# A change to a kernel

A Trainium2 kernel in raw Bass. Each change is traced through the code before it is run; then its result is given, and at the end why.

## The inputs

The reference program's inputs, by name, type and shape:

~~~text
L0_attn_x: float32 [2, 4096, 256]
L0_attn_W_in: float32 [256, 1024]
L0_attn_b_in: float32 [1024]
L0_attn_conv_w: float32 [512, 1, 4]
L0_attn_conv_b: float32 [512]
L0_attn_W_x: float32 [512, 32]
L0_attn_b_x: float32 [32]
L0_attn_W_dt: float32 [512, 512]
L0_attn_b_dt: float32 [512]
L0_attn_A_log: float32 [512, 16]
L0_attn_D: float32 [512]
L0_attn_W_out: float32 [512, 256]
L0_attn_b_out: float32 [256]
L0_ffn_w1_w: float32 [1024, 256]
L0_ffn_w1_s: float32 [1024]
L0_ffn_w2_w: float32 [1024, 256]
L0_ffn_w2_s: float32 [1024]
L0_ffn_h1_w: float32 [1024, 1024]
L0_ffn_h1_s: float32 [1024]
L0_ffn_h2_w: float32 [1024, 1024]
L0_ffn_h2_s: float32 [1024]
L0_ffn_w3_w: float32 [256, 1024]
L0_ffn_w3_s: float32 [256]
~~~

## The kernel

This version passes the check below. Parts that the changes do not touch are left out, as marked.

~~~python
from contextlib import ExitStack
import concourse.bass as bass
from concourse import mybir
F32 = mybir.dt.float32
F32R = mybir.dt.float32r
ALU = mybir.AluOpType
ACT = mybir.ActivationFunctionType
P = 128
T = 512
TB = T // P
LN_EPS = 1e-5
EXP_LN = "natural_log_exp_and_others"
def mamba_block(nc, w, x, x1, b_scratch):
    NBATCH, SEQ, DM = x.shape
    DI, NS = w["A_log"].shape
    NTAP = w["conv_w"].shape[2]
    G = DI // P
    KM = DM // P
    Q = 4
    NQ = NS // Q
    STEPS = NQ * G
    S = SEQ // T
    NPROJ = 2 * G
    NFRONT = KM + NPROJ + 1 + G
    FB = 3
    DVE_HALVES = (1, 2, 4, 5, 6, 8, 11, 13)
    POOL_HALVES = ()
    HALVES = tuple(sorted(DVE_HALVES + POOL_HALVES))
    PROJ_STEPS = (1, 2, 5, 6)
    TAP_STEP = 3
    CONV_STEP = 4
    SILU_STEP = 8
    B_STEP = 9
    DT_STEP = 11
    Y_GROUPS = 2
    OUT_STEPS = (3, 4)
    RES_STEPS = (4, 5)
    NORM_STEP = 7
    ROOT_STEP = 8
    SCALE_STEP = 9
    X_STEP = 10
    assert NBATCH == 2 and NFRONT % FB == 0 and STEPS == 16 and len(HALVES) % 2 == 0 and NPROJ == 2 * len(PROJ_STEPS)
    ctx = ExitStack()
    with ctx:
        def sb(name, shape, dt=F32):
            return ctx.enter_context(nc.sbuf_tensor(name, shape, dt))
        def sem(name):
            return ctx.enter_context(nc.semaphore(name))
        w_in = sb("w_in", [P, KM, 2 * DI])
        w_dt = sb("w_dt", [P, G, DI])
        w_b = sb("w_b", [P, G, NS])
        w_out = sb("w_out", [P, G, DM])
        b_in = sb("b_in", [P, NPROJ])
        conv_w = sb("conv_w", [P, G, NTAP])
        conv_b = sb("conv_b", [P, G])
        b_dt = sb("b_dt", [P, G])
        d_skip = sb("d_skip", [P, G])
        b_b = sb("b_b", [NS, 1])
        b_out = sb("b_out", [P, DM])
        a_log = sb("a_log", [P, G, NS])
        a_neg = sb("a_neg", [P, G, NS])
        ident = sb("ident", [P, P])
        x_tok = sb("x_tok", [P, 2, TB, DM])
        xT = sb("xT", [P, KM, T])
        xh_pad = sb("xh_pad", [P, G, NTAP - 1 + T])
        carry = sb("carry", [P, 2, G, NTAP - 1])
        u = sb("u", [P, 2, G, T])
        zs = sb("zs", [P, 2, G, T])
        dt_raw = sb("dt_raw", [P, T])
        dt_exp = sb("dt_exp", [P, T])
        dt_ln = sb("dt_ln", [P, T])
        dt_tmp = sb("dt_tmp", [P, T])
        delta = sb("delta", [P, 2, G, T])
        du = sb("du", [P, 2, G, T])
        b_rows = xT[0:NS, 0, :]
        b_all = sb("b_all", [P, NS, T])
        decay = sb("decay", [P, 2, Q, T])
        drive = sb("drive", [P, 2, Q, T])
        h = sb("h", [P, 2, Q, T])
        pairs = sb("pairs", [P, 2, Q // 2, T])
        state = sb("state", [P, 2, G, NS])
        r = sb("r", [P, TB, DM])
        stats = sb("stats", [P, TB, 6])
        mv = sb("mv", [P, TB, 2])
        rs = sb("rs", [P, 4, TB])
        ysum = [ctx.enter_context(nc.psum_tensor(f"ysum{g}", [P, T], F32)) for g in range(G)]
        front = [ctx.enter_context(nc.psum_tensor(f"front{i}", [P, T], F32)) for i in range(FB)]
        attn = ctx.enter_context(nc.psum_tensor("attn", [P, 2, DM], F32))
        weights_in = sem("weights_in")
        ident_zero = sem("ident_zero")
        ident_ready = sem("ident_ready")
        a_ready = sem("a_ready")
        a_exp = sem("a_exp")
        x_loaded = [sem(f"x_loaded{b}") for b in range(2)]
        front_full = sem("front_full")
        front_evac = sem("front_evac")
        first_tap = sem("first_tap")
        conv_done = sem("conv_done")
        carried = sem("carried")
        gates = sem("gates")
        act_chain = sem("act_chain")
        dve_chain = sem("dve_chain")
        delta_done = sem("delta_done")
        du_done = sem("du_done")
        b_stored = sem("b_stored")
        b_loaded = [sem(f"b_loaded{q}") for q in range(NQ)]
        decay_done = sem("decay_done")
        drive_done = sem("drive_done")
        scanned = sem("scanned")
        saved = sem("saved")
        h_summed = sem("h_summed")
        dve_halved = sem("dve_halved")
        pool_halved = sem("pool_halved")
        y_done = sem("y_done")
        y_evac = sem("y_evac")
        attn_full = sem("attn_full")
        x_used = sem("x_used")
        residual = sem("residual")
        rs_ln = sem("rs_ln")
        var_ready = sem("var_ready")
        x1_ready = sem("x1_ready")
        x1_stored = sem("x1_stored")
        sp_passed = sem("sp_passed")
        dve_passed = sem("dve_passed")
        SOFT = 4
        block = ctx.enter_context(nc.Block())
        weight_loads = [
            (w_in[:], w["W_in"].rearrange("(k p) n -> p k n", p=P)),
            (w_dt[:], w["W_dt"].rearrange("(k p) n -> p k n", p=P)),
            (w_b[:], w["W_x"].rearrange("(k p) n -> p k n", p=P)[:, :, NS:2 * NS]),
            (w_out[:], w["W_out"].rearrange("(k p) n -> p k n", p=P)),
            (b_in[:], w["b_in"].rearrange("(k p) -> p k", p=P)),
            (conv_w[:], w["conv_w"].rearrange("(k p) o t -> p k (o t)", p=P)),
            (conv_b[:], w["conv_b"].rearrange("(k p) -> p k", p=P)),
            (b_dt[:], w["b_dt"].rearrange("(k p) -> p k", p=P)),
            (d_skip[:], w["D"].rearrange("(k p) -> p k", p=P)),
            (b_b[:], w["b_x"].rearrange("(n o) -> n o", o=1)[NS:2 * NS, :]),
            (b_out[:], w["b_out"].rearrange("(o n) -> o n", o=1).broadcast_to([P, DM])),
            (a_log[:], w["A_log"].rearrange("(k p) n -> p k n", p=P)),
        ]
        WEIGHTS = 16 * len(weight_loads)
        def for_tiles(eng, body):
            for b in range(2):
                body(0, b)
            with eng.Fori(1, S - 1) as s:
                for b in range(2):
                    body(s, b)
            for b in range(2):
                body(S - 1, b)
        def is_first(s, b):
            return isinstance(s, int) and s == 0 and b == 0
        def wait_halved(eng, n, i):
            steps, halved = (DVE_HALVES, dve_halved) if i in DVE_HALVES else (POOL_HALVES, pool_halved)
            wait(eng, halved, len(steps) * n + steps.index(i) + 1)
        def wait_pair_slot(eng, n, i):
            j = HALVES.index(i) - 2
            before, tile = (HALVES[j], n) if j >= 0 else (HALVES[j + len(HALVES)], n - 1)
            wait(eng, h_summed, STEPS * tile + before + 1)
        def halve(eng, i):
            slot = HALVES.index(i) % 2
            return eng.tensor_tensor(pairs[:, slot], h[:, i % 2, 0:Q // 2, :], h[:, i % 2, Q // 2:Q, :], ALU.add)
        def is_last(s, b):
            return isinstance(s, int) and s == S - 1 and b == 1
        def wait(eng, semaphore, value):
            if not (isinstance(value, int) and value <= 0):
                eng.wait_ge(semaphore, value)
        @block.sync
        def _(sp):
            for dst, src in weight_loads:
                sp.dma_start(dst, src, allow_slow_non_contiguous=True).then_inc(weights_in, 16)
            def load_x(s, b):
                sp.dma_start(x_tok[:, b], x[b, bass.ds(s * T, T), :].rearrange("(c p) d -> p c d", p=P)
                             ).then_inc(x_loaded[b], 16)
            def move_b(n, between=lambda: None):
                for q in range(NQ):
                    wait(sp, b_loaded[q], 16 * n)
                wait(sp, front_evac, NFRONT * n + KM + NPROJ + 1)
                sp.dma_start(b_scratch, b_rows).then_inc(b_stored, 16)
                wait(sp, b_stored, 16 * n + 16)
                sp.sem_inc(sp_passed, 1)
                for q in range(NQ):
                    if q == NQ - 1:
                        between()
                    wait(sp, drive_done, 2 * (STEPS * (n - 1) + (q + 1) * G))
                    sp.dma_start(b_all[:, q * Q:(q + 1) * Q, :],
                                 b_scratch[q * Q:(q + 1) * Q, :].rearrange("(o n) t -> o n t", o=1)
                                 .broadcast_to([P, Q, T])).then_inc(b_loaded[q], 16)
            def store_x1(s, b, n):
                wait(sp, x1_ready, TB * n + TB)
                sp.sem_inc(sp_passed, 1)
                sp.dma_start(x1[b, bass.ds(s * T, T), :].rearrange("(c p) d -> p c d", p=P), r[:]
                             ).then_inc(x1_stored, 16)
            load_x(0, 0)
            load_x(0, 1)
            move_b(0)
            def tile(s, b):
                n = 2 * s + b
                if not is_first(s, b):
                    store_x1(s if b == 1 else s - 1, 1 - b, n - 1)
                if is_last(s, b):
                    return
                def next_x():
                    if not (isinstance(s, int) and s == S - 1):
                        wait(sp, x_used, n + 1)
                        sp.sem_inc(sp_passed, 1)
                        load_x(s + 1, b)
                move_b(n + 1, next_x)
            for_tiles(sp, tile)
            store_x1(S - 1, 1, 2 * S - 1)
            sp.wait_ge(x1_stored, 16 * 2 * S)
        @block.gpsimd
        def _(pool):
            nc.gpsimd.memset(ident[:], 0.0).then_inc(ident_zero, 1)
            pool.wait_ge(ident_zero, 1)
            nc.gpsimd.affine_select(out=ident[:], in_=ident[:], compare_op=ALU.not_equal, fill=1.0,
                                    base=0, pattern=[[-1, P]], channel_multiplier=1).then_inc(ident_ready, 1)
            def tile(s, b):
                n = 2 * s + b
                for q in range(NQ):
                    pool.wait_ge(b_loaded[q], 16 * n + 16)
                    for g in range(G):
                        i = q * G + g
                        if q == 0:
                            pool.wait_ge(du_done, G * n + g + 1)
                        for k in range(0, Q, 2):
                            wait(pool, scanned, Q * (STEPS * n + i - 2) + k + 2)
                            nc.gpsimd.tensor_tensor(
                                drive[:, i % 2, k:k + 2], b_all[:, q * Q + k:q * Q + k + 2, :],
                                du[:, b, g:g + 1, :].broadcast_to([P, 2, T]), ALU.mult
                            ).then_inc(drive_done, 1)
            for_tiles(pool, tile)
        @block.scalar
        def _(act):
            act.wait_ge(weights_in, WEIGHTS)
            act.preload_act_table_set(EXP_LN)
            nc.scalar.activation(a_neg[:], a_log[:], ACT.Exp).then_inc(a_exp, 1)
            def evacuate(n, i, dst, bias=None):
                act.wait_ge(front_full, NFRONT * n + i + 1)
                rows = dst.shape[0]
                if bias is None:
                    nc.scalar.copy(dst, front[i % FB][:rows, :]).then_inc(front_evac, 1)
                else:
                    nc.scalar.activation(dst, front[i % FB][:rows, :], ACT.Identity, bias=bias
                                         ).then_inc(front_evac, 1)
            def front_part(n, b, i, half):
                if i == 0:
                    wait(act, b_stored, 16 * n)
                    evacuate(n, half, xT[:, half, :])
                elif i in PROJ_STEPS:
                    first = 2 * PROJ_STEPS.index(i)
                    if first == G:
                        wait(act, attn_full, 2 * (n - 1))
                    j = first + half
                    if j < G:
                        if j == 0:
                            wait(act, conv_done, G * n)
                        evacuate(n, KM + j, xh_pad[:, j, NTAP - 1:], b_in[:, j:j + 1])
                    else:
                        evacuate(n, KM + j, zs[:, b, j - G, :], b_in[:, j:j + 1])
                elif i in (TAP_STEP, TAP_STEP + 1):
                    g = 2 * (i - TAP_STEP) + half
                    act.wait_ge(front_evac, NFRONT * n + KM + g + 1)
                    act.wait_ge(carried, 2 * n + 2)
                    wait(act, y_done, G * (n - 1))
                    nc.scalar.activation(u[:, b, g, :], xh_pad[:, g, 0:T], ACT.Identity,
                                         bias=conv_b[:, g:g + 1], scale=conv_w[:, g, 0:1]
                                         ).then_inc(first_tap, 1)
                elif i == SILU_STEP and half == 1:
                    act.wait_ge(front_evac, NFRONT * n + KM + NPROJ)
                    nc.scalar.activation(zs[:, b], zs[:, b], ACT.Silu).then_inc(gates, 1)
                    act.wait_ge(conv_done, G * n + G)
                    nc.scalar.activation(u[:, b], u[:, b], ACT.Silu).then_inc(gates, 1)
                    act.preload_act_table_set(EXP_LN)
                elif i == B_STEP and half == 1:
                    evacuate(n, KM + NPROJ, b_rows, b_b[:])
                elif DT_STEP <= i < DT_STEP + G and half == 1:
                    g = i - DT_STEP
                    wait(act, delta_done, G * n + g)
                    evacuate(n, KM + NPROJ + 1 + g, dt_raw[:], b_dt[:, g:g + 1])
                    act.wait_ge(front_evac, NFRONT * n + KM + NPROJ + 2 + g)
                    link = SOFT * (G * n + g)
                    nc.scalar.activation(dt_ln[:], dt_raw[:], ACT.Abs).then_inc(act_chain, 1)
                    act.wait_ge(act_chain, link + 1)
                    nc.scalar.activation(dt_exp[:], dt_ln[:], ACT.Exp, scale=-1.0).then_inc(act_chain, 1)
                    act.wait_ge(act_chain, link + 2)
                    nc.scalar.activation(dt_tmp[:], dt_exp[:], ACT.Identity, bias=1.0).then_inc(act_chain, 1)
                    nc.scalar.activation(dt_ln[:], dt_exp[:], ACT.Ln, bias=1.0).then_inc(act_chain, 1)
            for i in range(STEPS):
                for half in range(2):
                    front_part(0, 0, i, half)
            def tail_part(n, i):
                if i == ROOT_STEP:
                    act.wait_ge(var_ready, n + 1)
                    nc.scalar.activation(rs[:, 1], rs[:, 0], ACT.Ln).then_inc(rs_ln, 1)
                    act.wait_ge(rs_ln, 2 * n + 1)
                    nc.scalar.activation(rs[:, 2], rs[:, 1], ACT.Exp, scale=-0.5).then_inc(rs_ln, 1)
            def tile(s, b):
                n = 2 * s + b
                for q in range(NQ):
                    for g in range(G):
                        i = q * G + g
                        if q == 0:
                            act.wait_ge(delta_done, G * n + g + 1)
                        wait(act, scanned, Q * (STEPS * n + i - 1))
                        if is_first(s, b) and i == 0:
                            act.wait_ge(a_ready, 1)
                        for k in range(Q):
                            st = q * Q + k
                            nc.scalar.activation(decay[:, i % 2, k], delta[:, b, g, :], ACT.Exp,
                                                 scale=a_neg[:, g, st:st + 1]).then_inc(decay_done, 1)
                            if k % 2 == 1 and i >= 1 and not is_last(s, b):
                                front_part(n + 1, 1 - b, i - 1, k // 2)
                        if not is_first(s, b):
                            tail_part(n - 1, i)
                if not is_last(s, b):
                    for half in range(2):
                        front_part(n + 1, 1 - b, STEPS - 1, half)
            for_tiles(act, tile)
            tail_part(2 * S - 1, ROOT_STEP)
        @block.tensor
        def _(pe):
            def free_bank(n, i):
                wait(pe, front_evac, NFRONT * n + i - FB + 1)
            def front_part(n, b, i, s_next):
                if i == 0:
                    pe.wait_ge(x_loaded[b], 16 * s_next + 16)
                    for k in range(KM):
                        free_bank(n, k)
                        for c in range(TB):
                            mm = nc.tensor.transpose(front[k % FB][:, c * P:(c + 1) * P],
                                                     x_tok[:, b, c, k * P:(k + 1) * P], ident[:])
                        mm.then_inc(front_full, 1)
                elif i in PROJ_STEPS:
                    if i == 1:
                        pe.wait_ge(front_evac, NFRONT * n + KM)
                    first = 2 * PROJ_STEPS.index(i)
                    for j in range(first, first + 2):
                        free_bank(n, KM + j)
                        for k in range(KM):
                            mm = nc.tensor.matmul(front[(KM + j) % FB][:], w_in[:, k, j * P:(j + 1) * P],
                                                  xT[:, k, :], start=(k == 0), stop=(k == KM - 1))
                        mm.then_inc(front_full, 1)
                elif i == B_STEP:
                    pe.wait_ge(gates, 2 * n + 2)
                    m = KM + NPROJ
                    free_bank(n, m)
                    for k in range(G):
                        mm = nc.tensor.matmul(front[m % FB][:NS, :], w_b[:, k, :], u[:, b, k, :],
                                              start=(k == 0), stop=(k == G - 1))
                    mm.then_inc(front_full, 1)
                elif DT_STEP <= i < DT_STEP + G:
                    g = i - DT_STEP
                    m = KM + NPROJ + 1 + g
                    free_bank(n, m)
                    for k in range(G):
                        mm = nc.tensor.matmul(front[m % FB][:], w_dt[:, k, g * P:(g + 1) * P], u[:, b, k, :],
                                              start=(k == 0), stop=(k == G - 1))
                    mm.then_inc(front_full, 1)
            def tail_part(n, b, i):
                if i in OUT_STEPS:
                    half = OUT_STEPS.index(i)
                    pe.wait_ge(y_done, G * n + G)
                    wait(pe, residual, 2 * n + half)
                    for c in range(2):
                        tb = 2 * half + c
                        for k in range(G):
                            mm = nc.tensor.matmul(attn[:, c, :], zs[:, b, k, tb * P:(tb + 1) * P], w_out[:, k, :],
                                                  start=(k == 0), stop=(k == G - 1))
                    mm.then_inc(attn_full, 1)
            pe.wait_ge(weights_in, WEIGHTS)
            pe.wait_ge(ident_ready, 1)
            for i in range(STEPS):
                front_part(0, 0, i, 0)
            def tile(s, b):
                n = 2 * s + b
                for q in range(NQ):
                    for g in range(G):
                        i = q * G + g
                        if not is_last(s, b):
                            front_part(n + 1, 1 - b, i, s + b)
                        if i in HALVES:
                            wait_halved(pe, n, i)
                            states = [pairs[:, HALVES.index(i) % 2, k, :] for k in range(Q // 2)]
                        else:
                            pe.wait_ge(scanned, Q * (STEPS * n + i + 1))
                            states = [h[:, i % 2, k, :] for k in range(Q)]
                        if q == 0:
                            wait(pe, y_evac, G * (n - 1) + g + 1)
                        for k, hk in enumerate(states):
                            mm = nc.tensor.matmul(ysum[g][:], ident[:], hk, start=(q == 0 and k == 0),
                                                  stop=(q == NQ - 1 and k == len(states) - 1))
                        mm.then_inc(h_summed, 1)
                        if not is_first(s, b):
                            tail_part(n - 1, 1 - b, i)
            for_tiles(pe, tile)
            for i in OUT_STEPS:
                tail_part(2 * S - 1, 1, i)
        @block.vector
        def _(dve):
            dve.wait_ge(weights_in, WEIGHTS)
            dve.wait_ge(a_exp, 1)
            nc.vector.memset(state[:], 0.0).then_inc(saved, 1)
            nc.vector.memset(carry[:], 0.0).then_inc(carried, 1)
            nc.vector.tensor_scalar(a_neg[:], a_neg[:], -1.0, None, ALU.mult).then_inc(a_ready, 1)
            def front_part(n, b, i, chain):
                if i == 0:
                    dve.wait_ge(carried, 2 * n + 1)
                    wait(dve, conv_done, G * n)
                    nc.vector.tensor_copy(xh_pad[:, :, 0:NTAP - 1], carry[:, b]).then_inc(carried, 1)
                if CONV_STEP <= i < CONV_STEP + G:
                    g = i - CONV_STEP
                    dve.wait_ge(first_tap, G * n + g + 1)
                    for t in range(1, NTAP):
                        if t > 1:
                            chain[0] += 1
                            dve.wait_ge(dve_chain, chain[0])
                        last = nc.vector.scalar_tensor_tensor(
                            u[:, b, g, :], xh_pad[:, g, t:t + T], conv_w[:, g, t:t + 1], u[:, b, g, :],
                            ALU.mult, ALU.add)
                        last.then_inc(conv_done if t == NTAP - 1 else dve_chain, 1)
                    if g == G - 1:
                        nc.vector.tensor_copy(carry[:, b], xh_pad[:, :, T:T + NTAP - 1]).then_inc(carried, 1)
                if DT_STEP + 1 <= i < DT_STEP + 1 + G:
                    g = i - DT_STEP - 1
                    dve.wait_ge(act_chain, SOFT * (G * n + g) + SOFT)
                    nc.vector.scalar_tensor_tensor(dt_exp[:], dt_tmp[:], -1.0, dt_exp[:],
                                                   ALU.add, ALU.subtract).then_inc(dve_chain, 1)
                    nc.vector.scalar_tensor_tensor(dt_ln[:], dt_raw[:], 0.0, dt_ln[:],
                                                   ALU.max, ALU.add).then_inc(dve_chain, 1)
                    chain[0] += 2
                    dve.wait_ge(dve_chain, chain[0])
                    nc.vector.tensor_tensor(delta[:, b, g, :], dt_ln[:], dt_exp[:], ALU.subtract
                                            ).then_inc(delta_done, 1)
                    dve.wait_ge(delta_done, G * n + g + 1)
                    nc.vector.tensor_tensor(du[:, b, g, :], delta[:, b, g, :], u[:, b, g, :], ALU.mult
                                            ).then_inc(du_done, 1)
            def tail_part(n, b, i, chain):
                for g in range(Y_GROUPS * i, min(Y_GROUPS * (i + 1), G)):
                    dve.wait_ge(h_summed, STEPS * n + STEPS)
                    nc.vector.scalar_tensor_tensor(u[:, b, g, :], u[:, b, g, :], d_skip[:, g:g + 1], ysum[g][:],
                                                   ALU.mult, ALU.add).then_inc(y_evac, 1)
                    dve.wait_ge(y_evac, G * n + g + 1)
                    nc.vector.tensor_tensor(zs[:, b, g, :], u[:, b, g, :], zs[:, b, g, :], ALU.mult).then_inc(y_done, 1)
                if i in RES_STEPS:
                    half = RES_STEPS.index(i)
                    dve.wait_ge(attn_full, 2 * n + half + 1)
                    dve.wait_ge(x_used, n + 1)
                    part = r[:, 2 * half:2 * half + 2, :]
                    nc.vector.tensor_tensor(part, attn[:], part, ALU.add).then_inc(residual, 1)
                if i == NORM_STEP:
                    dve.wait_ge(residual, 2 * n + 2)
                    for c in range(TB):
                        nc.vector.bn_stats(stats[:, c], r[:, c]).then_inc(dve_chain, 1)
                    chain[0] += TB
                    dve.wait_ge(dve_chain, chain[0])
                    dve.sem_inc(dve_passed, 1)
                    for c in range(TB):
                        nc.vector.bn_aggr(mv[:, c], stats[:, c]).then_inc(dve_chain, 1)
                    chain[0] += TB
                    dve.wait_ge(dve_chain, chain[0])
                    nc.vector.tensor_scalar(rs[:, 0], mv[:, :, 1], LN_EPS, None, ALU.add).then_inc(var_ready, 1)
                if i == SCALE_STEP:
                    dve.wait_ge(rs_ln, 2 * n + 2)
                    nc.vector.tensor_tensor(rs[:, 1], rs[:, 2], rs[:, 2], ALU.mult).then_inc(dve_chain, 1)
                    chain[0] += 1
                    dve.wait_ge(dve_chain, chain[0])
                    nc.vector.tensor_tensor(rs[:, 1], rs[:, 1], rs[:, 0], ALU.mult).then_inc(dve_chain, 1)
                    chain[0] += 1
                    dve.wait_ge(dve_chain, chain[0])
                    nc.vector.tensor_scalar(rs[:, 1], rs[:, 1], -0.5, 1.5, ALU.mult, ALU.add).then_inc(dve_chain, 1)
                    chain[0] += 1
                    dve.wait_ge(dve_chain, chain[0])
                    nc.vector.tensor_tensor(rs[:, 3], rs[:, 1], rs[:, 2], ALU.mult).then_inc(dve_chain, 1)
                    chain[0] += 1
                    dve.wait_ge(dve_chain, chain[0])
                    for c in range(TB):
                        nc.vector.tensor_scalar(r[:, c], r[:, c], mv[:, c, 0:1], rs[:, 3, c:c + 1],
                                                ALU.subtract, ALU.mult).then_inc(x1_ready, 1)
            FRONT_LINKS = G * (NTAP - 2) + 2 * G
            TAIL_LINKS = 2 * TB + 4
            chain = [0]
            for i in range(STEPS):
                front_part(0, 0, i, chain)
            assert chain[0] == FRONT_LINKS
            def tile(s, b):
                n = 2 * s + b
                start = FRONT_LINKS * (n + 1) + TAIL_LINKS * (0 if is_first(s, b) else (n - 1))
                chain = [start]
                for q in range(NQ):
                    for g in range(G):
                        i = q * G + g
                        before, m = ((i - 2), n) if i >= 2 else (i - 2 + STEPS, n - 1)
                        if before in HALVES:
                            wait_halved(dve, m, before)
                        else:
                            wait(dve, h_summed, STEPS * m + before + 1)
                        if q == 0 and g == 0:
                            dve.wait_ge(saved, 1 + STEPS * (n - 1) if not is_first(s, b) else 1)
                        for k in range(Q):
                            st = q * Q + k
                            if k % 2 == 0:
                                dve.wait_ge(drive_done, 2 * (STEPS * n + i) + k // 2 + 1)
                            dve.wait_ge(decay_done, Q * (STEPS * n + i) + k + 1)
                            nc.vector.tensor_tensor_scan(h[:, i % 2, k, :], decay[:, i % 2, k, :],
                                                         drive[:, i % 2, k, :], state[:, b, g, st:st + 1],
                                                         ALU.mult, ALU.add).then_inc(scanned, 1)
                        dve.wait_ge(scanned, Q * (STEPS * n + i + 1))
                        nc.vector.tensor_copy(state[:, b, g, q * Q:(q + 1) * Q], h[:, i % 2, :, T - 1]
                                              ).then_inc(saved, 1)
                        if i in DVE_HALVES:
                            wait_pair_slot(dve, n, i)
                            halve(nc.vector, i).then_inc(dve_halved, 1)
                        if not is_first(s, b):
                            tail_part(n - 1, 1 - b, i, chain)
                        if not is_last(s, b):
                            front_part(n + 1, 1 - b, i, chain)
                        if i == X_STEP:
                            wait(dve, x1_stored, 16 * n)
                            nc.vector.tensor_tensor(r[:], x_tok[:, b],
                                                    b_out[:].rearrange("p (o d) -> p o d", o=1)
                                                    .broadcast_to([P, TB, DM]), ALU.add).then_inc(x_used, 1)
# ... lines 522 to 525 left out
def ffn_block(nc, w, x1, out):
    NBATCH, SEQ, DM = x1.shape
    H = w["h1_w"].shape[0]
    KM = DM // P
    KH = H // P
    S = SEQ // T
    NT = NBATCH * S
    SET = 4
    STAGES = 6
    RAW = 4
    HALF = KH // 2
    OUT = HALF + 4
    NSETS = OUT + 1
    assert NSETS % 2 == 1 and HALF == SET and TB == 4 and KM == 2
    shapes = (("w1_w", KM, H), ("w2_w", KM, H), ("h1_w", KH, H), ("h2_w", KH, H), ("w3_w", KH, DM))
    pieces = [(name, o, kb) for name, kb, n_out in shapes for o in range(n_out // P)]
    TURNS = sum((kb + SET - 1) // SET for _, _, kb in pieces)
    ctx = ExitStack()
    with ctx:
        def sb(name, shape, dt=F32, stack=ctx):
            return stack.enter_context(nc.sbuf_tensor(name, shape, dt))
        def sem(name):
            return ctx.enter_context(nc.semaphore(name))
# ... lines 549 to 564 left out
        def mode_tensors(tag, dt, parts):
            stack = ExitStack()
            with stack:
                m = {name: sb(f"{name}_{tag}", [P, kb, n_out], dt, stack) for name, kb, n_out in shapes}
                with ExitStack() as staging:
                    m["stage"] = sb(f"stage_{tag}", [P, STAGES, H], F32, staging)
                    m["junk"] = sb(f"junk_{tag}", [P, 2, T], F32, staging)
                m["xT"] = sb(f"xT_{tag}", [P, parts, KM, T], dt, stack)
                m["a"] = sb(f"act_a_{tag}", [P, parts, KH, T], dt, stack)
                m["b"] = sb(f"act_b_{tag}", [P, parts, KH, T], dt, stack)
                m["raw"] = sb(f"raw_{tag}", [P, RAW, T], F32, stack)
            return m
        split = mode_tensors("split", F32R, 2)
        whole = mode_tensors("whole", F32, 1)
        bank = [ctx.enter_context(nc.psum_tensor(f"bank{i}", [P, T], F32)) for i in range(2 * SET)]
# ... lines 580 to 589 left out
                def mode_sem(name):
                    return sem(f"{name}_{tag}")
# ... lines 592 to 617 left out
        def wait(eng, semaphore, value):
            if not (isinstance(value, int) and value <= 0):
                eng.wait_ge(semaphore, value)
        def for_tiles(eng, body):
            for b in range(2):
                body(0, b)
            with eng.Fori(1, S - 1) as s:
                for b in range(2):
                    body(s, b)
            for b in range(2):
                body(S - 1, b)
        def is_last(s, b):
            return isinstance(s, int) and s == S - 1 and b == 1
        def banks(i, b):
            h = (i + b) % 2
            return bank[SET * h:SET * h + SET]
        def by_mode(eng, program):
            eng.wait_ge(flag_ready, 1)
            count = eng.value_load(flag[0:1, 0:1], min_val=0, max_val=1)
            with eng.If(count == 0):
                program(split, sems_split, 2)
            with eng.Else():
                load_weights[eng](whole, sems_whole)
                program(whole, sems_whole, 1)
        def sp_weights(m, q):
            done, after = 0, []
            for i, (name, o, kb) in enumerate(pieces):
                if i >= STAGES:
                    nc.sync.wait_ge(q.turned, after[i - STAGES])
                nc.sync.dma_start(m["stage"][:, i % STAGES, 0:kb * P], w[name][o * P:(o + 1) * P, :]
                                  ).then_inc(q.stage_in[i % STAGES], 16)
                done += (kb + SET - 1) // SET
                after.append(done)
# ... lines 651 to 664 left out
        def kept_weights(m):
            t = 0
            for name, o, kb in pieces:
                for k0 in range(0, kb, SET):
                    width = min(SET, kb - k0)
                    yield (t, m[name][:, k0:k0 + width, o * P:(o + 1) * P],
                           bank[t % (2 * SET)][:, 0:width * P].rearrange("p (k o) -> p k o", k=width))
                    t += 1
        def act_weights(m, q):
            for t, kept, turned in kept_weights(m):
                nc.scalar.wait_ge(q.turned, t + 1)
                nc.scalar.copy(kept, turned).then_inc(q.kept, 1)
        def nothing(m, q):
            pass
        load_weights = {nc.sync: sp_weights, nc.tensor: pe_weights, nc.scalar: act_weights, nc.vector: nothing}
        @block.sync
        def _(sp):
# ... lines 682 to 687 left out
            def program(m, q, parts):
                def load_x(s, b):
                    sp.dma_start(x_tok[:, b], x1[b, bass.ds(s * T, T), :].rearrange("(c p) d -> p c d", p=P)
                                 ).then_inc(q.x_loaded[b], 16)
                def tile(s, b):
                    n = 2 * s + b
                    sp.wait_ge(q.y_ready, TB * n + TB)
                    sp.sem_inc(q.sp_passed, 1)
                    sp.dma_start(out[b, bass.ds(s * T, T), :].rearrange("(c p) d -> p c d", p=P), r[:]
                                 ).then_inc(q.y_stored, 16)
                    if not (isinstance(s, int) and s == S - 1):
                        load_x(s + 1, b)
                load_x(0, 0)
# ... lines 701 to 705 left out
        def _(pool):
            nc.gpsimd.memset(ident[:], 0.0).then_inc(ident_zero, 1)
            pool.wait_ge(ident_zero, 1)
            nc.gpsimd.affine_select(out=ident[:], in_=ident[:], compare_op=ALU.not_equal, fill=1.0,
                                    base=0, pattern=[[-1, P]], channel_multiplier=1).then_inc(ident_ready, 1)
        @block.tensor
        def _(pe):
            pe.wait_ge(ident_ready, 1)
            pe_weights(split, sems_split)
            pe.wait_ge(ones_ready, 1)
            pe.wait_ge(counted, 1)
            nc.tensor.matmul(bank[0][0:1, 0:1], differ_all[:], ones[:], start=True, stop=True
                             ).then_inc(count_full, 1)
            def program(m, q, parts):
                GATE_SETS = range(HALF)
                def free_set(n, i):
                    before, tile = (i - 2, n) if i >= 2 else (i - 2 + NSETS, n - 1)
                    if before in GATE_SETS:
                        wait(pe, q.dve_evac, (HALF + 1) * tile + before + 1)
                    elif before == OUT:
                        wait(pe, q.dve_evac, (HALF + 1) * tile + HALF + 1)
                    else:
                        wait(pe, q.act_evac, 4 * tile + before - HALF + 1)
                def product(dst, lhs, rhs, k, last_k):
                    for v in range(parts):
                        mm = nc.tensor.matmul(dst, lhs(v), rhs(v), start=(k == 0 and v == 0),
                                              stop=(k == last_k and v == parts - 1))
                    return mm
                def turn_x(b, s, target):
                    pe.wait_ge(q.x_loaded[b], 16 * s + 16)
                    for k in range(KM):
                        for c in range(TB):
                            mm = nc.tensor.transpose(target[k][:, c * P:(c + 1) * P],
                                                     x_tok[:, b, c, k * P:(k + 1) * P], ident[:])
                    mm.then_inc(q.x_full, 1)
                if parts == 1:
                    pe.wait_ge(q.kept, TURNS)
                turn_x(0, 0, banks(OUT, 1)[2:4])
                def tile(s, b):
                    n = 2 * s + b
                    pe.wait_ge(q.xT_ready, KM * n + KM)
                    for i in range(HALF):
                        free_set(n, i)
# ... lines 749 to 755 left out
                    for layer, (name, src) in enumerate((("h1_w", "a"), ("h2_w", "b"))):
                        for half in range(2):
                            i = HALF + 2 * layer + half
                            free_set(n, i)
                            for k in range(KH):
                                if half == 0:
                                    block_ready(n, layer, k)
                                for j in range(SET):
                                    o = half * SET + j
                                    mm = product(banks(i, b)[j][:],
                                                 lambda v: m[name][:, k, o * P:(o + 1) * P],
                                                 lambda v: m[src][:, v, k, :], k, KH - 1)
                            mm.then_inc(q.set_full, 1)
                    free_set(n, OUT)
                    if not is_last(s, b):
                        turn_x(1 - b, s + b, banks(OUT, b)[2:4])
                    for k in range(KH):
                        block_ready(n, 2, k)
                        for c in range(TB):
                            for v in range(parts):
                                mm = nc.tensor.matmul(
                                    banks(OUT, b)[c // 2][:, (c % 2) * DM:(c % 2 + 1) * DM],
                                    m["a"][:, v, k, c * P:(c + 1) * P], m["w3_w"][:, k, :],
                                    start=(k == 0 and v == 0 and c % 2 == 0),
                                    stop=(k == KH - 1 and v == parts - 1), skip_group_check=True)
                    mm.then_inc(q.set_full, 1)
                def block_ready(n, layer, k):
                    if parts == 2:
                        pe.wait_ge(q.high, 3 * KH * n + KH * layer + k + 1)
                        pe.wait_ge(q.low, 3 * KH * n + KH * layer + k + 1)
                    elif layer == 0:
                        pe.wait_ge(q.gated, KH * n + k + 1)
                    else:
                        pe.wait_ge(q.raw, 2 * KH * n + KH * (layer - 1) + k + 1)
                for_tiles(pe, tile)
            by_mode(pe, program)
        @block.scalar
        def _(act):
            act_weights(split, sems_split)
            act.wait_ge(scales_in, 16 * 5)
            def program(m, q, parts):
                def tile(s, b):
                    n = 2 * s + b
                    def gate_high(o):
                        act.wait_ge(q.gated, KH * n + o + 1)
                        nc.scalar.copy(m["a"][:, 0, o, :], m["raw"][:, o % RAW, :]).then_inc(q.high, 1)
                    for i in range(HALF):
                        act.wait_ge(q.set_full, NSETS * n + i + 1)
                        for j in range(2):
                            o = 2 * i + j
                            wait(act, q.gated, KH * n + o - 1)
                            nc.scalar.activation(gate[:, j], banks(i, b)[2 * j][:], ACT.Silu,
                                                 scale=s1[:, o:o + 1]).then_inc(q.gate_ready, 1)
                        if parts == 2 and i > 0:
                            for j in range(2):
                                gate_high(2 * i - 2 + j)
# ... lines 812 to 814 left out
                    for layer, (dst, scale) in enumerate((("b", s_h1), ("a", s_h2))):
                        for half in range(2):
                            i = HALF + 2 * layer + half
                            act.wait_ge(q.set_full, NSETS * n + i + 1)
                            for j in range(SET):
                                o = half * SET + j
                                src = banks(i, b)[j][:]
                                if parts == 1:
# ... lines 823 to 830 left out
                            if parts == 2:
                                act.wait_ge(q.high, 3 * KH * n + KH * (layer + 1) + half * SET + SET)
                            act.wait_ge(q.raw, 2 * KH * n + KH * layer + half * SET + SET)
                            act.sem_inc(q.act_evac, 1)
                    act.wait_ge(q.var_ready, n + 1)
# ... lines 836 to 839 left out
        def _(dve):
# ... lines 841 to 854 left out
            def program(m, q, parts):
                LINKS = 2 * TB + 1
                def x_parts(n, target):
                    dve.wait_ge(q.x_full, n + 1)
                    wait(dve, q.set_full, NSETS * (n - 1) + HALF)
                    for k in range(KM):
                        nc.vector.tensor_copy(m["xT"][:, 0, k, :], target[k][:]
                                              ).then_inc(q.xT_high if parts == 2 else q.xT_ready, 1)
                    if parts == 2:
                        for k in range(KM):
                            dve.wait_ge(q.xT_high, KM * n + k + 1)
                            nc.vector.tensor_tensor(m["xT"][:, 1, k, :], target[k][:],
                                                    m["xT"][:, 0, k, :].bitcast(F32), ALU.subtract
                                                    ).then_inc(q.xT_ready, 1)
                x_parts(0, banks(OUT, 1)[2:4])
                def low(n, layer, o, dst):
                    nc.vector.tensor_tensor(dst[:, 1, o, :], m["raw"][:, o % RAW, :],
                                            dst[:, 0, o, :].bitcast(F32), ALU.subtract).then_inc(q.low, 1)
                def tile(s, b):
                    n = 2 * s + b
                    def gate_low(o):
                        dve.wait_ge(q.high, 3 * KH * n + o + 1)
                        low(n, 0, o, m["a"])
                    for i in range(HALF):
# ... lines 879 to 888 left out
                        dve.sem_inc(q.dve_evac, 1)
                        if parts == 2 and i > 0:
                            for j in range(2):
                                gate_low(2 * i - 2 + j)
                    if parts == 2:
                        for o in range(KH - 2, KH):
                            gate_low(o)
                        for layer, dst in ((1, "b"), (2, "a")):
                            for o in range(KH):
                                if layer == 2 and o == SET and not is_last(s, b):
                                    x_parts(n + 1, banks(OUT, b)[2:4])
                                dve.wait_ge(q.raw, 2 * KH * n + KH * (layer - 1) + o + 1)
                                dve.wait_ge(q.high, 3 * KH * n + KH * layer + o + 1)
                                low(n, layer, o, m[dst])
                    elif not is_last(s, b):
                        x_parts(n + 1, banks(OUT, b)[2:4])
                    link = LINKS * n
# ... lines 906 to 912 left out
                    dve.wait_ge(q.o_scaled, TB // 2 * n + TB // 2)
                    if not is_last(s, b):
                        dve.wait_ge(q.xT_ready, KM * n + 2 * KM)
                    dve.sem_inc(q.dve_evac, 1)
# ... lines 917 to 936 left out
def build(nc, ins, out):
    x = ins["L0_attn_x"]
    NBATCH, SEQ, DM = x.shape
    NS = ins["L0_attn_A_log"].shape[1]
    x1 = nc.dram_tensor("x1_scratch", (NBATCH, SEQ, DM), F32).ap()
    b_scratch = nc.dram_tensor("b_scratch", (NS, T), F32).ap()
    mamba_block(nc, {k[len("L0_attn_"):]: v for k, v in ins.items() if "attn" in k}, x, x1, b_scratch)
    ffn_block(nc, {k[len("L0_ffn_"):]: v for k, v in ins.items() if "ffn" in k}, x1, out)
_OUT = ((2, 4096, 256), "float32")
def kernel(**inputs):
# ... lines 947 to 952 left out
    for name in inputs:
        a = _np.ascontiguousarray(inputs[name])
        arrays[f"in_{name}"] = a
        ins[name] = nc.dram_tensor(f"in_{name}", a.shape, _mybir.dt.from_np(a.dtype), kind="ExternalInput").ap()
    out = nc.dram_tensor("out_0", _OUT[0], _mybir.dt.from_np(_np.dtype(_OUT[1])), kind="ExternalOutput").ap()
# ... lines 958 to 961 left out
~~~

## The check

Each version is built for the chip and then run in the instruction-level simulator with its race detector on. The run must end, and the outputs must be finite and agree with the reference within bounds. A version can fail by a data race, a semaphore race, a deadlock, NaN or inf, wrong values, a read of memory that it has not written, or a refusal by the build. The simulator fills memory that was never written with NaN and refuses most reads of bytes that still belong to an earlier tile.

## Change 1, to the kernel above

~~~diff
--- before.py
+++ after.py
@@ -26,14 +26,14 @@
     DVE_HALVES = (1, 2, 4, 5, 6, 8, 11, 13)
     POOL_HALVES = ()
     HALVES = tuple(sorted(DVE_HALVES + POOL_HALVES))
-    PROJ_STEPS = (1, 2, 5, 6)
+    PROJ_STEPS = (1, 2, 7, 8)
     TAP_STEP = 3
     CONV_STEP = 4
     SILU_STEP = 8
     B_STEP = 9
     DT_STEP = 11
     Y_GROUPS = 2
-    OUT_STEPS = (3, 4)
+    OUT_STEPS = (4, 5)
     RES_STEPS = (4, 5)
     NORM_STEP = 7
     ROOT_STEP = 8
@@ -97,7 +97,8 @@
         first_tap = sem("first_tap")
         conv_done = sem("conv_done")
         carried = sem("carried")
-        gates = sem("gates")
+        u_gated = sem("u_gated")
+        z_gated = sem("z_gated")
         act_chain = sem("act_chain")
         dve_chain = sem("dve_chain")
         delta_done = sem("delta_done")
@@ -242,6 +243,9 @@
                 else:
                     nc.scalar.activation(dst, front[i % FB][:rows, :], ACT.Identity, bias=bias
                                          ).then_inc(front_evac, 1)
+            def gate_z(n, b):
+                act.wait_ge(front_evac, NFRONT * n + KM + NPROJ)
+                nc.scalar.activation(zs[:, b], zs[:, b], ACT.Silu).then_inc(z_gated, 1)
             def front_part(n, b, i, half):
                 if i == 0:
                     wait(act, b_stored, 16 * n)
@@ -266,10 +270,10 @@
                                          bias=conv_b[:, g:g + 1], scale=conv_w[:, g, 0:1]
                                          ).then_inc(first_tap, 1)
                 elif i == SILU_STEP and half == 1:
-                    act.wait_ge(front_evac, NFRONT * n + KM + NPROJ)
-                    nc.scalar.activation(zs[:, b], zs[:, b], ACT.Silu).then_inc(gates, 1)
                     act.wait_ge(conv_done, G * n + G)
-                    nc.scalar.activation(u[:, b], u[:, b], ACT.Silu).then_inc(gates, 1)
+                    nc.scalar.activation(u[:, b], u[:, b], ACT.Silu).then_inc(u_gated, 1)
+                    if not (isinstance(n, int) and n == 0):
+                        gate_z(n - 1, 1 - b)
                     act.preload_act_table_set(EXP_LN)
                 elif i == B_STEP and half == 1:
                     evacuate(n, KM + NPROJ, b_rows, b_b[:])
@@ -310,6 +314,9 @@
                                                  scale=a_neg[:, g, st:st + 1]).then_inc(decay_done, 1)
                             if k % 2 == 1 and i >= 1 and not is_last(s, b):
                                 front_part(n + 1, 1 - b, i - 1, k // 2)
+                        if is_last(s, b) and i == SILU_STEP + 1:
+                            gate_z(n, b)
+                            act.preload_act_table_set(EXP_LN)
                         if not is_first(s, b):
                             tail_part(n - 1, i)
                 if not is_last(s, b):
@@ -341,7 +348,7 @@
                                                   xT[:, k, :], start=(k == 0), stop=(k == KM - 1))
                         mm.then_inc(front_full, 1)
                 elif i == B_STEP:
-                    pe.wait_ge(gates, 2 * n + 2)
+                    pe.wait_ge(u_gated, n + 1)
                     m = KM + NPROJ
                     free_bank(n, m)
                     for k in range(G):
@@ -440,6 +447,7 @@
                     nc.vector.scalar_tensor_tensor(u[:, b, g, :], u[:, b, g, :], d_skip[:, g:g + 1], ysum[g][:],
                                                    ALU.mult, ALU.add).then_inc(y_evac, 1)
                     dve.wait_ge(y_evac, G * n + g + 1)
+                    dve.wait_ge(z_gated, n + 1)
                     nc.vector.tensor_tensor(zs[:, b, g, :], u[:, b, g, :], zs[:, b, g, :], ALU.mult).then_inc(y_done, 1)
                 if i in RES_STEPS:
                     half = RES_STEPS.index(i)
~~~

### Trace

1. Hunks in order.
 - Constants: `PROJ_STEPS` becomes `(1, 2, 7, 8)` and `OUT_STEPS` becomes `(4, 5)`. This moves the matmuls into `front[...]`, the evacuations into `xh_pad`/`zs`, and the `attn` matmuls. `SILU_STEP = 8` is context and stays.
 - Semaphores: `gates` is split into `u_gated` and `z_gated`.
 - ACT: new helper `gate_z(n, b)`, which waits on `front_evac`, applies Silu to `zs[:, b]` in place and increments `z_gated`.
 - ACT `SILU_STEP` branch: it now gates `u`, increments `u_gated`, and calls `gate_z(n - 1, 1 - b)` unless n is the integer 0.
 - ACT tile: in the last tile at i = 9, `gate_z(n, b)` and a table preload.
 - PE `B_STEP`: waits `u_gated` at n + 1.
 - DVE `tail_part`: an added wait `z_gated` at n + 1 before the `zs` product.

2. Sizes. DM is 256, so KM = 2. The assert `STEPS == 16` and `NPROJ == 2 * len(PROJ_STEPS)` with four entries give NPROJ = 8, G = 4 and NQ = 4. NFRONT = 2 + 8 + 1 + 4 = 15, a multiple of FB = 3. All the asserts still hold, because `PROJ_STEPS` keeps four entries. For i = 7, `first` is 2 * 2 = 4 = G, and for i = 8 it is 6.

3. PE, the prologue `for i in range(STEPS): front_part(0, 0, i, 0)`. At i = 0 it makes items 0 and 1, at i = 1 items 2 and 3, at i = 2 items 4 and 5. At i = 7 it makes items 6 and 7, and at i = 8 items 8 and 9. `free_bank(0, m)` waits `front_evac` for m - 2. Item 9 therefore needs seven or more evacuations, namely 9 - 3 + 1 = 7. The order of items is unchanged, so `front_full` counts still match item numbers.

4. PE at i = 9 runs `pe.wait_ge(u_gated, n + 1)` with n = 0, so it needs `u_gated` to reach 1. Which instruction supplies that? The only increment printed is `nc.scalar.activation(u[:, b], u[:, b], ACT.Silu).then_inc(u_gated, 1)`, inside ACT's `elif i == SILU_STEP and half == 1`.

5. Does ACT reach that line? The chain in ACT's `front_part` reads `if i == 0`, `elif i in PROJ_STEPS`, `elif i in (TAP_STEP, TAP_STEP + 1)`, `elif i == SILU_STEP and half == 1`. By hand, in the prologue:
 - i = 0: evacuations of items 0 and 1 into `xT`.
 - i = 1, 2: items 2 to 5 into `xh_pad[:, j, ...]`.
 - i = 3, 4: taps for g = 0 to 3, incrementing `first_tap` to 4.
 - i = 7: in `PROJ_STEPS`; `first == G`, where `wait(act, attn_full, 2 * (0 - 1))` is an integer at or below 0 and is skipped. Items 6 and 7 go to `zs`.
 - i = 8: 8 is now in `PROJ_STEPS`, so the second branch is taken for both halves; items 8 and 9 go to `zs`.
 The old tuple had 5 and 6, so 8 fell through to the Silu branch. Now the tuple contains 8 and the Silu branch also needs i == 8. That branch is unreachable for every i, half and n.

6. The consequence follows at once. No emitted instruction increments `u_gated`. PE stops at its i = 9 wait in the prologue, before the first tile. The waits are built in Python without complaint from any printed line; the asserts do not compare `SILU_STEP` with `PROJ_STEPS`.

7. Can another engine still advance and release PE? ACT at i = 9, half 1 runs `evacuate(0, 10, b_rows, ...)`, which waits `front_full` >= 11. PE has issued items 0 to 9, so the count stays at 10. ACT stops there. DVE finishes the convolution at i = 4 to 7 and at i = 12 waits `act_chain` >= 4, whose increments lie behind ACT's stop. Pool waits `b_loaded[0]` >= 16, from SP's `move_b(0)`. SP waits `front_evac` >= 0 + 2 + 8 + 1 = 11, but only 10 evacuations occur. Every engine is stopped, and none of the missing increments can come from anyone else.

8. Could something fail before that stop? The prologue prefix is checked for races.
 - `zs[:, 0]` is written by the evacuations at i = 7 and 8; nothing reads it yet.
 - `front` bank reuse is covered by `free_bank`: item 8 uses bank 2, last used by item 5, and waits `front_evac` >= 6, which ACT's evacuation of item 5 supplies.
 - `xT` is read by the projections at i = 7 and 8; the next writer of those bytes in the prologue is the `b_rows` evacuation, which never runs.
 - The taps wait `front_evac` at 0 + 2 + g + 1 and `carried` >= 2; the convolution waits `first_tap`. These lines are untouched.
 So this prefix shows no unordered pair, and no NaN reader: PE's matmuls on ungated `u` are behind the stuck wait.

9. The remaining places, briefly.
 - `gate_z(n - 1, 1 - b)`, called from `front_part(n + 1, 1 - b, ...)`, would name tile n and buffer b, which is consistent. It sits in the dead branch too. The only live `gate_z` is in the last tile, so DVE's wait `z_gated` >= n + 1 for n = 0 would also be unmet at the second tile. This is a second stop, met later.
 - `OUT_STEPS = (4, 5)` against `RES_STEPS = (4, 5)`: DVE at step 4 waits `attn_full` >= 2n + 1, which PE issues in its own step 4 after `y_done` from DVE steps 0 and 1. PE's half 1 waits `residual` >= 2n + 1. PE's step 4 does not need DVE's step 5, so the pair itself makes no cycle.
 - One more semaphore than before is far from the 256 on the core, of which some are reserved.
 - `gate_z` reads and writes SBUF from ScalarE, which is a legal operand placement.

10. Weighing. The certain fault, on every schedule, is the shadowed Silu branch: `u_gated` is waited for and never incremented, and all five engines of the block stop within the prologue. The `z_gated` shortfall is the same cause met later. Left-out parts of `mamba_block` follow its vector program and cannot add an ACT increment ahead of PE's wait. The forecast is a hang, reported as a deadlock.

Verdict before the run: it deadlocks (chance of passing: 2 in 100).

### Result

The version deadlocked.

~~~text
DeadlockException: Deadlock detected!
simulate(): machine quiescent with 23 timeline(s) still parked — deadlock:
  core 0 I-1048: parked on SemWait { wait: SyncWait { sync_type: semaphore, id: 107, ant_name: Some("front_full"), wait_mode: sem_ge_imm, wait_value: Some(11), wait_reg: None }, receive_overhead_ns: 8 }
  core 0 I-2366: parked on SemWait { wait: SyncWait { sync_type: semaphore, id: 112, ant_name: Some("u_gated"), wait_mode: sem_ge_imm, wait_value: Some(1), wait_reg: None }, receive_overhead_ns: 12 }
  core 0 I-292: parked on SemWait { wait: SyncWait { sync_type: semaphore, id: 119, ant_name: Some("b_loaded0"), wait_mode: sem_ge_imm, wait_value: Some(16), wait_reg: None }, receive_overhead_ns: 8 }
  core 0 I-3478: parked on SemWait { wait: SyncWait { sync_type: semaphore, id: 114, ant_name: Some("act_chain"), wait_mode: sem_ge_imm, wait_value: Some(4), wait_reg: None }, receive_overhead_ns: 7 }
[cut]
~~~

## Trying a fix

Steps 5 to 7 found this: with 8 in `PROJ_STEPS`, the Silu `elif` is dead. The cut message shows PE parked on `u_gated` 1, ACT on `front_full` 11, Pool on `b_loaded0` 16 and DVE on `act_chain` 4. The branch must run after step 8's evacuations.

~~~diff
--- before.py
+++ after.py
@@ -270,5 +270,5 @@
                                          bias=conv_b[:, g:g + 1], scale=conv_w[:, g, 0:1]
                                          ).then_inc(first_tap, 1)
-                elif i == SILU_STEP and half == 1:
+                if i == SILU_STEP and half == 1:
                     act.wait_ge(conv_done, G * n + G)
                     nc.scalar.activation(u[:, b], u[:, b], ACT.Silu).then_inc(u_gated, 1)
~~~

ACT now evacuates items 8 and 9, then increments `u_gated` before PE needs it at step 9. Each later front part gates the preceding tile's z, and the last tile gates its own, so `z_gated` reaches 2 * S. The late writes to `zs` still wait for `attn_full`, and the bank order holds. The remaining risk is a cycle or race that the early stop hid around the delayed projections or `OUT_STEPS`; none appears in the waits. Chance of passing: 90 in 100.

The patched version passed the check.

The run confirms the cure: the check passes with both halves of the change kept, including `OUT_STEPS = (4, 5)`; the patched version was not run on a chip. It adds no wait and gives up no part of the change. "The branch must run after step 8's evacuations" is too strong: that Silu touches `u` alone, and the `gate_z` call beside it touches the `zs` buffer of the preceding tile, not the one that step 8 fills, so the branch had to run, not to run after them. The printed chains show no second collision to mend.

## Why change 1 failed

The rule comes from the code: an `elif` is skipped once an earlier test holds, and a wait whose count has no increment left is never met. Before the change 8 was not in `PROJ_STEPS`, which protected the Silu branch.

A chip would hang too: the Trainium skill's page on debugging hangs lists unsatisfiable semaphore waits as a cause (not run).

The trace in hindsight. Step 5 decided it, and the printed part of the message shows the values that steps 4 and 7 derived for PE, ACT, DVE and Pool; SP's wait is not in that part.

Step 10 is false in "all five engines of the block stop within the prologue": Pool's lines ahead of its tiles only build `ident`, and it parks at its first `b_loaded[0]` wait inside `tile(0, 0)`.

Step 1 is false where it says that the constants move the evacuations into `xh_pad`. `PROJ_STEPS` keeps 1 and 2, so items 2 to 5 stay where they were, as step 5 shows; only the items that go to `zs` move.

Step 9's "far from the 256" does not count `ffn_block`, whose semaphores are partly left out.

Step 9's second stop, `z_gated` unmet for tile 0, is absent from the patched version: `front_part(1, ...)` now calls `gate_z(0, 0)`. The failing version never got that far. Step 9's finding that `OUT_STEPS` and `RES_STEPS` at (4, 5) make no cycle is borne out by the pass, since the patched version keeps both.

To carry over. When a step constant moves in a schedule dispatched by an `if`/`elif` chain, check whether its new value equals one tested by another branch of the chain. The later of the two branches is then skipped at that value, so check what it alone supplies, such as the only increment of a semaphore that another engine waits for.
